# A change to a kernel

A Trainium2 kernel in Tile. Each change is traced through the code before it is run; then its result is given, and at the end why.

## The inputs

From the reference program:

~~~python
kernel_name = 'mk_perceiver_d4_seqx_r4_c9b012'
~~~

The reference program's inputs, by name, type and shape:

~~~text
x: float32 [32, 32, 256]
ctx_768: float32 [32, 257, 192]
L0_xattn_Wq: float32 [256, 256]
L0_xattn_bq: float32 [256]
L0_xattn_Wk: float32 [192, 256]
L0_xattn_bk: float32 [256]
L0_xattn_Wv: float32 [192, 256]
L0_xattn_bv: float32 [256]
L0_xattn_Wo: float32 [256, 256]
L0_xattn_bo: float32 [256]
L0_attn_Wq: float32 [256, 256]
L0_attn_Wk: float32 [256, 256]
L0_attn_Wv: float32 [256, 256]
L0_attn_Wo: float32 [256, 256]
L0_attn_Wqp: float32 [256, 256]
L0_attn_Wkp: float32 [256, 256]
L0_attn_lambda_raw: float32 [16]
L0_ffn_gate_w: float32 [256, 8]
L0_ffn_gate_b: float32 [8]
L0_ffn_w1: float32 [8, 256, 1024]
L0_ffn_b1: float32 [8, 1024]
L0_ffn_w2: float32 [8, 1024, 256]
L0_ffn_b2: float32 [8, 256]
L1_xattn_Wq: float32 [256, 256]
L1_xattn_bq: float32 [256]
L1_xattn_Wk: float32 [192, 256]
L1_xattn_bk: float32 [256]
L1_xattn_Wv: float32 [192, 256]
L1_xattn_bv: float32 [256]
L1_xattn_Wo: float32 [256, 256]
L1_xattn_bo: float32 [256]
L1_attn_w_qkv: float32 [256, 768]
L1_attn_w_out: float32 [256, 256]
L1_attn_b_out: float32 [256]
L1_attn_gamma: float32 [256]
L1_attn_beta: float32 [256]
L1_ffn_gate: float32 [256, 16]
L1_ffn_W1: float32 [16, 256, 512]
L1_ffn_b1: float32 [16, 512]
L1_ffn_W2: float32 [16, 512, 256]
L1_ffn_b2: float32 [16, 256]
L2_xattn_Wq: float32 [256, 512]
L2_xattn_Wk: float32 [192, 512]
L2_xattn_Wv: float32 [192, 512]
L2_xattn_Wo: float32 [512, 256]
L2_xattn_bo: float32 [256]
L2_attn_attention_mask: int32 [4, 512]
L2_attn_ln_attn_g: float32 [256]
L2_attn_ln_attn_b: float32 [256]
L2_attn_Wq: float32 [256, 256]
L2_attn_bq: float32 [256]
L2_attn_Wk: float32 [256, 256]
L2_attn_bk: float32 [256]
L2_attn_Wv: float32 [256, 256]
L2_attn_bv: float32 [256]
L2_attn_ln_conv_g: float32 [256]
L2_attn_ln_conv_b: float32 [256]
L2_attn_conv_w: float32 [256, 64, 4]
L2_attn_conv_b: float32 [256]
L2_attn_ln_boom_g: float32 [256]
L2_attn_ln_boom_b: float32 [256]
L2_attn_Wb: float32 [1024, 256]
L2_attn_bb: float32 [1024]
L2_attn_Wu: float32 [256, 1024]
L2_attn_bu: float32 [256]
L2_ffn_Wr: float32 [256, 8]
L2_ffn_br: float32 [8]
L2_ffn_W1: float32 [8, 256, 256]
L2_ffn_b1: float32 [8, 256]
L2_ffn_W2: float32 [8, 256, 256]
L2_ffn_b2: float32 [8, 256]
L3_xattn_Wq: float32 [256, 256]
L3_xattn_bq: float32 [256]
L3_xattn_Wk: float32 [192, 256]
L3_xattn_bk: float32 [256]
L3_xattn_Wv: float32 [192, 256]
L3_xattn_bv: float32 [256]
L3_attn_Wq: float32 [256, 16, 16]
L3_attn_Wk: float32 [256, 16, 16]
L3_attn_Wv: float32 [256, 16, 16]
L3_attn_Wout: float32 [16, 16, 256]
L3_ffn_qw: float32 [256, 256]
L3_ffn_qb: float32 [256]
L3_ffn_kw: float32 [256, 64]
L3_ffn_kb: float32 [64]
L3_ffn_vw: float32 [256, 64]
L3_ffn_vb: float32 [64]
L3_ffn_ow: float32 [256, 256]
L3_ffn_ob: float32 [256]
L3_ffn_gate_w: float32 [256, 8]
L3_ffn_w1: float32 [8, 256, 512]
L3_ffn_w2: float32 [8, 512, 256]
L3_ffn_norm1_w: float32 [256]
L3_ffn_norm2_w: float32 [256]
~~~

## The kernel

This version passes the check below. Parts that the changes do not touch are left out, as marked.

~~~python
from contextlib import ExitStack
import concourse.bass as bass
import concourse.tile as tile
from concourse import mybir
from concourse.masks import make_identity
from concourse._compat import with_exitstack
F32 = mybir.dt.float32
U32 = mybir.dt.uint32
I32 = mybir.dt.int32
AF = mybir.ActivationFunctionType
ALU = mybir.AluOpType
AX = mybir.AxisListType
# ... lines 13 to 45 left out
class Kernel:
# ... lines 47 to 117 left out
    def setup(self):
# ... lines 119 to 126 left out
        for i in range(NT):
            xi = self.t(self.const, [P, D], f"x{i}")
            nc.sync.dma_start(xi, a["x"][i * P : (i + 1) * P, :])
            self.x.append(xi)
# ... lines 131 to 176 left out
    def part_last(self, g):
        nc = self.nc
        for ctx, last, m in ((self.ctxA, self.lastA, 4), (self.ctxB, self.lastB, 2)):
            v = ctx.rearrange("p (b k) -> p b k", k=LK)[:, g * m : (g + 1) * m, :]
            by = last[:, g * m : (g + 1) * m]
            nc.vector.tensor_copy(by.unsqueeze(2), v[:, :, LK - 1 : LK])
            nc.vector.tensor_tensor(v, v, by.unsqueeze(2).to_broadcast([P, m, LK]), ALU.subtract)
        for odd in range(2):
            r = slice(64 * odd, 64 * odd + 64)
            nc.vector.tensor_copy(
                self.lastZ[r, 4 * g : 4 * g + 4].rearrange("p (i o) -> p o i", o=2)[:, odd], self.lastB[r, 2 * g : 2 * g + 2]
            )
    def made_early(self, L):
        nc, pre = self.nc, f"L{L}_xattn_"
        self.kb, self.vb = (self.t(self.const, [P, 2, B], n, 1) for n in ("kb", "vb"))
        wk, wv = (self.load_wc(self.a[pre + n]) for n in ("Wk", "Wv"))
        def steps(bs, place, queue):
            if bs[0] == 0:
                self.of_last(self.kb, wk, 0, B, pre + "bk")
                yield
            for b0 in bs[::2]:
                pss = [self.mm_ps() for _ in range(2)]
                for f in range(2):
# ... lines 200 to 206 left out
                    if f == 0:
                        yield
                yield
# ... lines 210 to 213 left out
                yield
            if bs[0] == 0:
                self.of_last(self.vb, wv, 0, B, self.value_bias(L))
                yield
# ... lines 218 to 226 left out
            self.mm(ps[:, 0 : b1 - b0], w[:, 1, fs], self.lastZ[:, b0:b1], False, True)
            self.nc.scalar.activation(out[:, f, b0:b1], ps[:, 0 : b1 - b0], AF.Identity, bias=self.col(bias, f))
    def transpose_tile(self, src, dst, c0, gb=None):
        nc = self.nc
        tp = self.tp_ps()
        for c in range(2):
            nc.tensor.transpose(tp[:, c * P : (c + 1) * P], src[:, c * P : (c + 1) * P], self.ident)
        if gb is None:
            self.copy(dst[:, :, c0 : c0 + P], tp[:, 0:256].rearrange("p (c t) -> p c t", c=2))
        else:
            for c in range(2):
                nc.vector.tensor_scalar(
                    dst[:, c, c0 : c0 + P], tp[:, c * P : (c + 1) * P], self.col(gb[0], c), self.col(gb[1], c), ALU.mult, ALU.add
                )
    def norm(self, src, dst=None):
        nc = self.nc
        mv = self.t(self.small, [P, HT, 2], "mv")
        for i in range(HT):
            st = self.t(self.small, [P, 6], "st")
            nc.vector.bn_stats(st, src[i])
            nc.vector.bn_aggr(mv[:, i, :], st)
        rstd = self.rsqrt(mv[:, :, 1], HT, EPS)
        out = []
        for i in range(HT):
            h = dst[i] if dst else self.t(self.act, [P, D], "h", 4)
            nc.vector.tensor_scalar(h, src[i], mv[:, i, 0:1], rstd[:, i : i + 1], ALU.subtract, ALU.mult)
            out.append(h)
        return out
    def norm_half(self, hf, dst=None, gb=None, src=None):
        src = src or self.x
        hT = self.t(self.act, [P, 2, 512], "hT", 3)
        s = slice(hf * HT, (hf + 1) * HT)
        for i, h in enumerate(self.norm(src[s], dst[s] if dst else None)):
            self.transpose_tile(h, hT, i * P, gb)
        return hT
    def norm_T(self, src, dst=None, gb=None):
        return [self.norm_half(hf, dst, gb, src) for hf in range(NH)]
    def project_T(self, dst, hT, w, nc_out, bias=None, func=AF.Identity):
        for f in range(nc_out):
            ps = self.mm_ps()
            for c in range(2):
                self.mm(ps, w[:, c, f * P : (f + 1) * P], hT[:, c, :], c == 0, c == 1)
            if bias is None and func is AF.Identity:
                self.copy(dst[:, f, :], ps)
            elif bias is None:
                self.nc.scalar.activation(dst[:, f, :], ps, func)
            else:
                self.nc.scalar.activation(dst[:, f, :], ps, func, bias=self.col(bias, f))
    def project_out(self, aT, w, n_in):
        ps = self.mm_ps()
        for c in range(n_in):
            self.mm(ps[:, 0:D], aT(c), w[:, c, :], c == 0, c == n_in - 1)
        return ps[:, 0:D]
    def add_row(self, row):
        for i in range(NT):
            self.nc.gpsimd.tensor_tensor(self.x[i], self.x[i], row, ALU.add)
    def softmax_row(self, src, p, g, scale, mx, sm):
        self.nc.scalar.activation(p[:, g, :], src, AF.Exp, bias=mx[:, g : g + 1], scale=scale, accum_out=sm[:, g : g + 1])
    def xattn_heads(self, L, clip=None, ready=False, between=None):
        nc, a, tc = self.nc, self.a, self.tc
        scale = 0.25
        pre = f"L{L}_xattn_"
        wq = self.load_w(a[pre + "Wq"])
        wk, wv = self.load_wc(a[pre + "Wk"]), self.load_wc(a[pre + "Wv"])
        wo = self.load_w(a[pre + "Wo"])
        bo = self.load_row(pre + "bo")
        if L == 0:
            for g in range(2, 8):
                self.load_ctx_group(g, nc.sync)
        with ExitStack() as st:
            outer = st.enter_context(tc.tile_pool(name=f"xo{L}", bufs=2))
            hT = []
            aT = [self.t(outer, [P, 2, 512], "aT", 2) for _ in range(NH)]
            bq = self.t(outer, [P, 2, 2], "bq", 1)
            kb, vb = (self.kb, self.vb) if ready else (self.t(outer, [P, 2, B], n, 1) for n in ("kb", "vb"))
            def queries(pool, hf):
                q = self.t(pool, [P, 2, 16, 2, S], "qx", 2)
                for f in range(2):
                    ps = self.mm_ps()
                    for c in range(2):
# ... lines 307 to 312 stand in the diff
                    hT.append(self.t(self.act, [P, 2, 512], "hT", 3))
                    for i, hi in enumerate(h):
                        tp = self.tp_ps()
                        for c in range(2):
                            nc.tensor.transpose(tp[:, c * P : (c + 1) * P], hi[:, c * P : (c + 1) * P], self.ident)
                        nc.scalar.copy(hT[-1][:, :, i * P : (i + 1) * P], tp[:, 0:256].rearrange("p (c t) -> p c t", c=2))
                turned(self.norm(self.x[half[0]]))
                at = COL_AT[pre + "bq"]
                nc.vector.tensor_tensor(
                    bq, self.cols[:, at].unsqueeze(2).to_broadcast([P, 2, 2]), self.parity.unsqueeze(1).to_broadcast([P, 2, 2]), ALU.mult
                )
                nc.vector.reduce_sum(heads, self.cst("hm16").rearrange("p (r e) -> p r e", e=2), axis=AX.X)
                if between:
# ... lines 326 to 338 stand in the diff
                    nc.vector.tensor_tensor(
                        v[:, f], v[:, f], vb[:, f, hf * 16 : hf * 16 + 16].unsqueeze(2).to_broadcast([P, 16, S]), ALU.add
                    )
            def project(hf):
# ... lines 343 to 349 stand in the diff
                def last_scores(b0, b1):
                    n = b1 - b0
                    if not ready:
                        self.of_last(kb, wk, b0, b1, pre + "bk")
                    prod = self.t(pool, [P, 2, 8, 2, S], "prod", 1)
                    for f in range(2):
                        nc.gpsimd.tensor_tensor(
                            prod[:, f].rearrange("p b e s -> p b (e s)"),
                            qx[b0 // 16][:, f, b0 % 16 : b0 % 16 + n].rearrange("p b e s -> p b (e s)"),
                            kb[:, f, b0:b1].unsqueeze(2).to_broadcast([P, n, 2 * S]), ALU.mult,
                        )
                    yield
                    ps = self.mm_ps()
                    for b in range(n):
                        for f in range(2):
                            self.mm(ps[64 * f : 64 * f + 64, 4 * b : 4 * b + 4], prod[:, f, b, :, :], heads)
                    nc.scalar.activation(
                        last[:, b0 // 2 : b1 // 2].rearrange("p i r o -> p i o r"),
                        ps[:, 0 : 4 * n].rearrange("p (i o r) -> p i o r", o=2, r=4), AF.Copy, scale=scale,
                    )
                    yield
                def keys(i):
                    if ready:
                        kt = self.t(pool, [P, 2, 2, 256], "kt", 3)
                        for o in range(2):
                            nc.sync.dma_start(kt[:, o], self.kT[2 * i + o].rearrange("p (f k) -> p f k", f=2))
                        return kt.rearrange("p o f k -> p f o k")
                    kt = self.t(pool, [P, 2, 2, 256], "kt", 2)
                    pss = [self.mm_ps() for _ in range(2)]
                    for f in range(2):
                        fs, at = slice(f * P, (f + 1) * P), slice(f * 256, f * 256 + 256)
                        for o, ps in enumerate(pss):
                            k0 = (2 * i + o) * LK
                            self.mm(ps[:, at], wk[:, 0, fs], self.ctxA[:, k0 : k0 + 256], True, False)
                        for o, ps in enumerate(pss):
                            r = slice(64 * o, 64 * o + 64)
                            self.mm(ps[:, at], wk[r, 1, fs], self.ctxB[r, i * LK : i * LK + 256], False, True)
                    for o, ps in enumerate(pss):
                        (nc.scalar.copy if o else nc.vector.tensor_copy)(kt[:, :, o], ps.rearrange("p (f k) -> p f k", f=2))
                    return kt
                def values(i):
                    v = self.t(pool, [P, 2, 2, D], "v", 3)
                    pss = [self.mm_ps() for _ in range(2)]
                    for j in range(2):
                        for o, ps in enumerate(pss):
                            k0 = (2 * i + o) * LK + j * P
                            self.mm(ps[:, j * D : (j + 1) * D], self.ctxA[:, k0 : k0 + P], wv[:, 0, :], True, False)
                        for o, ps in enumerate(pss):
                            r, k0 = slice(64 * o, 64 * o + 64), i * LK + j * P
                            self.mm(ps[:, j * D : (j + 1) * D], self.ctxB[r, k0 : k0 + P], wv[r, 1, :], False, True)
                        if j == 1 and ready:
                            yield v
                        if j == 1:
                            for o, ps in enumerate(pss):
                                nc.scalar.copy(v[:, o], ps.rearrange("p (j d) -> p j d", j=2))
                        yield v
                def scores(i, kt):
                    scs = [self.sc_ps(), self.sc_ps()]
                    for o in range(2):
                        for f in range(2):
                            for r in range(4):
                                rs, b = slice(32 * r, 32 * r + 32), 2 * i + o
                                self.mm(
                                    scs[r // 2][64 * f : 64 * f + 64, r % 2, o * 256 : o * 256 + 256],
                                    qx[b // 16][rs, f, b % 16, :, :], kt[rs, f, o, :],
                                )
                    return scs
                def maxima(i, k, sc):
                    less = self.t(self.small, [P, 2, 2], "less")
                    la, mx = (v[:, i, 2 * k : 2 * k + 2, :] for v in (last, most))
                    nc.vector.reduce_max(mx, sc.rearrange("p r (o k) -> p r o k", o=2), axis=AX.X)
                    nc.vector.scalar_tensor_tensor(mx, mx, scale, la, ALU.mult, ALU.add)
                    nc.vector.tensor_tensor(mx, mx, la, ALU.max)
                    nc.vector.tensor_tensor(less, la, mx, ALU.subtract)
                    return less
                def exponentials(i, k, sc, less):
                    p = self.t(pool, [P, 2, 2, 256], "p", 4)
                    for g in range(2):
                        for o in range(2):
                            nc.scalar.activation(
                                p[:, g, o, :], sc[:, g, o * 256 : o * 256 + 256], AF.Exp, bias=less[:, g, o : o + 1], scale=scale,
                                accum_out=sums[:, i, 2 * k + g, o : o + 1],
                            )
                    nc.scalar.activation(less, less, AF.Exp)
                    return p
                def over_sums(i, k, less, p, engines=(nc.vector, nc.gpsimd)):
                    sm = sums[:, i, 2 * k : 2 * k + 2, :]
                    nc.vector.tensor_tensor(sm, sm, less, ALU.add)
                    r = self.t(self.small, [P, 2, 2], "over")
                    nc.vector.reciprocal(r, sm)
                    for g, eng in enumerate(engines):
                        eng.tensor_tensor(p[:, g], p[:, g], r[:, g].unsqueeze(2).to_broadcast([P, 2, 256]), ALU.mult)
                def turn(o, ps_, copies=(nc.vector.tensor_copy,) * 2):
                    pT = self.t(pool, [P, 2, 4, P], "pT", 2)
                    for j in range(2):
                        tp = self.tp_ps()
                        for r in range(4):
                            nc.tensor.transpose(tp[:, r * P : (r + 1) * P], ps_[r // 2][:, r % 2, o, j * P : (j + 1) * P], self.ident)
                        copies[j](pT[:, j].rearrange("p r t -> p (r t)"), tp)
                    return pT
                def weigh(o, pT, v):
                    ps = self.mm_ps()
                    for f in range(2):
                        for j in range(2):
                            for r in range(4):
                                rs = slice(32 * r, 32 * r + 32)
                                self.mm(
                                    ps[rs, f * 64 : f * 64 + 64], v[:, o, j, f * P + 32 * r : f * P + 32 * r + 32],
                                    pT[:, j, r, f * 64 : f * 64 + 64], j == 0, j == 1,
                                )
                    return ps
                def own(b, ps):
                    src = ps[:, 0:P].rearrange("p (f e s) -> p e f s", f=2, e=2)
                    tmp = self.t(pool, [P, 2, S], "own", 2)
                    dst = aT[b // 16].rearrange("p f (b s) -> p f b s", s=S)[:, :, b % 16, :]
                    nc.vector.tensor_scalar(tmp, src[:, 0], self.parity[:, 0:1], None, ALU.mult)
                    nc.vector.scalar_tensor_tensor(dst, src[:, 1], self.parity[:, 1:2], tmp, ALU.mult, ALU.add)
                def of_keys_ready():
                    kts = [keys(0), keys(1)]
                    early = {n: last_scores(b0, b0 + 8) for n, b0 in ((2, 8), (6, 16), (10, 24))}
                    first = last_scores(0, 8)
                    next(first)
                    *_, v = values(0)
                    next(first)
                    done = held = None
                    for i in range(B // 2 + 2):
                        now, more = i < B // 2, i + 1 < B // 2
                        if now:
                            scs = scores(i, kts.pop(0))
                        if i + 2 < B // 2:
                            kts.append(keys(i + 2))
                        if held:
                            o1 = weigh(1, *held[1:])
                        if more:
                            vs = values(i + 1)
                            next(vs)
                        if now:
                            ls = [maxima(i, 0, scs[0])]
                            ps_ = [exponentials(i, 0, scs[0], ls[0])]
                        if held:
                            own(2 * held[0] + 1, o1)
                        if i in early:
# ... lines 492 to 497 stand in the diff
                            next(vs)
                        if now:
                            ps_.append(exponentials(i, 1, scs[1], ls[1]))
                            over_sums(i, 0, ls[0], ps_[0], (nc.gpsimd,) * 2)
                        if done:
                            pT1 = turn(1, done[1], (nc.vector.tensor_copy, nc.scalar.copy))
                        if more:
                            new_v = next(vs)
                        if i in early:
                            next(early[i])
                        if done:
                            o0 = weigh(0, pT0, done[2])
                            own(2 * done[0], o0)
                            held = (done[0], pT1, done[2])
                        else:
                            held = None
                        if now:
                            over_sums(i, 1, ls[1], ps_[1])
                        if i == 9:
                            add_last(0)
                        done = (i, ps_, v) if now else None
                        v = new_v
                    add_last(1)
                def of_keys_made():
                    early = {n: last_scores(b0, b0 + 8) for n, b0 in ((2, 8), (6, 16), (10, 24))}
                    first = last_scores(0, 8)
                    next(first)
                    kt = keys(0)
                    *_, v = values(0)
                    next(first)
                    new_v = v
                    done = held = None
                    for i in range(B // 2 + 2):
                        now, more = i < B // 2, i + 1 < B // 2
                        if now:
                            scs = scores(i, kt)
                        if held:
                            o1 = weigh(1, *held[1:])
                        if now:
                            ls = [maxima(i, 0, scs[0])]
                            ps_ = [exponentials(i, 0, scs[0], ls[0])]
                        if held:
# ... lines 540 to 545 stand in the diff
                            next(early[i])
                        if i in (8, 14):
                            self.of_last(vb, wv, i // 14 * 16, i // 14 * 16 + 16, self.value_bias(L))
                        if i == 9:
                            add_last(0)
                        if done:
                            pT0 = turn(0, done[1])
                        if more:
                            kt = keys(i + 1)
                            vs = values(i + 1)
                            next(vs)
                        if now:
                            ps_.append(exponentials(i, 1, scs[1], ls[1]))
                            over_sums(i, 0, ls[0], ps_[0])
                        if done:
                            pT1 = turn(1, done[1])
                            o0 = weigh(0, pT0, done[2])
                        if i in early:
                            next(early[i])
                        if more:
                            new_v = next(vs)
                        if done:
                            own(2 * done[0], o0)
                            held = (done[0], pT1, done[2])
                        else:
                            held = None
                        if now:
                            over_sums(i, 1, ls[1], ps_[1])
                            done = (i, ps_, v)
                            v = new_v
                        else:
                            done = None
                        if i == 10 and not clip:
                            project(0)
# ... lines 580 to 586 stand in the diff
                    junk = self.t(pool, [P, 128], "junk", 1)
                    flat = lambda v: v.rearrange("p i r o -> p (i r o)")
                    for n, (v, by, op) in enumerate(((most, clip, ALU.is_le), (most, 200.0 - clip, ALU.is_ge), (sums, 3e38, ALU.is_le))):
                        nc.vector.tensor_scalar(junk, flat(v), by, 0.0, op, ALU.add, accum_out=good[:, n : n + 1])
                    nc.vector.reduce_sum(good[:, 3:4], good[:, 0:3], axis=AX.X)
                    ps = self.mm_ps()
                    self.mm(ps[:, 0:1], self.ones, good[:, 3:4])
                    flag = self.tu(self.small, [P, 1], "flag", 1)
                    nc.vector.tensor_scalar(flag, ps[:, 0:1], 3.0 * P * 128 - 0.5, None, ALU.is_lt)
            if clip:
                again = nc.values_load(flag[0:1, 0:1], min_val=0, max_val=1, skip_runtime_bounds_check_because="a comparison's result")
                with tc.If(again > 0), tc.tile_pool(name=f"xg{L}", bufs=2) as pool:
                    self.xattn_guarded(pool, [queries(pool, hf) for hf in range(NH)], kb, wk, wv, aT, clip)
                    for hf in range(NH):
                        add_last(hf)
                project(0)
            project(1)
    def xattn_guarded(self, pool, qx, kb, wk, wv, aT, clip):
        nc = self.nc
        scale = 0.25
        guard = self.nan_guard(wv, pool)
        def keys_values(i):
            bs = (2 * i, 2 * i + 1)
            rows = (slice(0, 64), slice(64, P))
            kts = [self.t(pool, [P, 2, LK], "kt", 4) for _ in bs]
            vs = [self.t(pool, [P, 2, D], "v", 4) for _ in bs]
            for f in range(2):
                fs = slice(f * P, (f + 1) * P)
                pss = [self.mm_ps() for _ in bs]
                for b, ps in zip(bs, pss):
                    self.mm(ps[:, 0:LK], wk[:, 0, fs], self.ctxA[:, b * LK : (b + 1) * LK], True, False)
                for r, ps in zip(rows, pss):
                    self.mm(ps[:, 0:LK], wk[r, 1, fs], self.ctxB[r, i * LK : (i + 1) * LK], False, True)
                for b, ps, kt in zip(bs, pss, kts):
                    nc.scalar.activation(kt[:, f, :], ps[:, 0:LK], AF.Identity, bias=kb[:, f, b : b + 1])
            pss = [self.mm_ps() for _ in bs]
            for j in range(2):
                for b, ps in zip(bs, pss):
                    k0 = b * LK + j * P
                    self.mm(ps[:, j * D : (j + 1) * D], self.ctxA[:, k0 : k0 + P], wv[:, 0, :], True, False)
                for r, ps in zip(rows, pss):
                    k0 = i * LK + j * P
                    self.mm(ps[:, j * D : (j + 1) * D], self.ctxB[r, k0 : k0 + P], wv[r, 1, :], False, True)
            for ps, v in zip(pss, vs):
                self.copy(v, ps.rearrange("p (j d) -> p j d", j=2))
            return kts, vs
        def front(b, kt):
            q = qx[b // 16]
            out = []
            scs = [self.sc_ps(), self.sc_ps()]
            for f in range(2):
                for r in range(4):
                    rs = slice(32 * r, 32 * r + 32)
                    self.mm(scs[r // 2][64 * f : 64 * f + 64, r % 2, 0:LK], q[rs, f, b % 16, :, :], kt[rs, f, :])
            for k, sc in enumerate(scs):
                p = self.t(pool, [P, 2, LK], "p", 4)
                mx = self.t(self.small, [P, 2], "mx")
                sm = self.t(self.small, [P, 2], "sm")
                src = sc[:, :, 0:LK]
                src = guard["clip"](2 * b + k, src, p, clip / scale, mx)
                nc.vector.tensor_scalar(mx, mx, -scale, None, ALU.mult)
                for g in range(2):
                    self.softmax_row(src[:, g, :], p, g, scale, mx, sm)
                nc.vector.reciprocal(sm, sm)
                nc.vector.tensor_scalar(p[:, 0, 0:256], p[:, 0, 0:256], sm[:, 0:1], None, ALU.mult)
                nc.gpsimd.tensor_tensor(p[:, 1, 0:256], p[:, 1, 0:256], sm[:, 1:2].to_broadcast([P, 256]), ALU.mult)
                out.append(p)
            return out
        def back(b, ps_, v, o):
            pT = self.t(pool, [P, 2, 4, P], "pT", 2)
            for j in range(2):
                tp = self.tp_ps()
                for r in range(4):
                    nc.tensor.transpose(tp[:, r * P : (r + 1) * P], ps_[r // 2][:, r % 2, j * P : (j + 1) * P], self.ident)
                self.copy(pT[:, j], tp.rearrange("p (r t) -> p r t", r=4))
            for f in range(2):
                for j in range(2):
                    for r in range(4):
                        rs = slice(32 * r, 32 * r + 32)
                        out = o[rs, (b % 2 * 2 + f) * 64 : (b % 2 * 2 + f + 1) * 64]
# ... lines 667 to 674 left out
        before = None
# ... lines 676 to 690 left out
    def value_bias(self, L):
        return "L1_xattn_bv_" if L else "L0_xattn_bv"
# ... lines 693 to 761 left out
    def xattn_turned(self):
# ... lines 763 to 767 left out
        with ExitStack() as st:
# ... lines 769 to 778 left out
            def queries(n, f, uA, uB):
                ts = slice(n % 2 * TQ, n % 2 * TQ + TQ)
                ps = self.mm_ps()
                for c in range(2):
                    self.mm(ps[:, 0:TQ], wq[:, c, f * P : (f + 1) * P], hT[n // 2][:, c, ts], c == 0, c == 1)
                q = self.t(pool, [P, TQ], "q", 2)
                nc.scalar.copy(q, ps[:, 0:TQ])
                yield
                ps = self.sc_ps()
                for e, es in enumerate(heads):
                    self.mm(ps[:, e, 0:TQ], wkT[es, f, 0:P], q[es, :])
                for o in range(2):
                    for e, es in enumerate(heads):
                        qs = q[es, :].rearrange("p (i o s) -> p o i s", o=2, s=S)[:, o]
                        self.mm(ps[64 * o : 64 * o + 64, e, TQ : TQ + P], wkT[es, f, P:DC], qs)
                hs = slice(2 * f, 2 * f + 2)
                nc.vector.tensor_copy(uB[:, :, hs, :].rearrange("p b e s -> p e b s"), ps[:, :, TQ : TQ + P].rearrange("p e (b s) -> p e b s", s=S))
                nc.scalar.copy(uA[:, :, hs, :].rearrange("p b e s -> p e b s"), ps[:, :, 0:TQ].rearrange("p e (b s) -> p e b s", s=S))
                yield
# ... lines 798 to 846 left out
            def values(n, uA, uB):
# ... lines 848 to 863 left out
                yield
                ps = [self.project_out(lambda c: oT[:, c, t * P : (t + 1) * P], wo, 4) for t in range(2)]
                yield
                for t in range(2):
                    self.onto_x(2 * n + t, ps[t])
                yield
            eng = mybir.EngineType
            with tc.manual_schedule(engines={eng.PE, eng.DVE, eng.Activation}):
                us = [fresh()]
                first = [queries(0, f, *us[0]) for f in range(4)]
                next(first[0])
                for f in range(4):
                    if f < 3:
                        next(first[f + 1])
                    next(first[f])
                before = None
                vals = None
                for m in range(NQ * 4 + 4):
# ... lines 882 to 887 left out
                    if now and n + 1 < NQ:
                        if i == 0:
                            us.append(fresh())
                        more = queries(n + 1, i, *us[n + 1])
                        next(more)
# ... lines 893 to 900 left out
                    if now:
                        less.append(maxima(sc[:, 1, :]))
                        got.append(exponentials(sc[:, 1, :], less[1]))
                    if i == 1 and n >= 1:
                        next(vals)
                    if more:
                        next(more)
                    if now:
                        over_sums(*got[0], less[0])
                    if i == 2 and n >= 1:
                        next(vals)
                    if before:
                        means(before[0], before[1], *us[before[0]], rows, pTs)
                    if i == 2 and n >= 1:
                        next(vals)
# ... lines 916 to 1030 left out
    def attention(self, pool, wv, bv, wo, soften, causal, end):
# ... lines 1032 to 1077 left out
        before = []
        def step(*args):
# ... lines 1080 to 1082 left out
            if got:
                before.append(got)
# ... lines 1085 to 1124 left out
    def l0_attn(self):
# ... lines 1126 to 1135 left out
        with ExitStack() as st:
# ... lines 1137 to 1143 left out
            def phases(n):
# ... lines 1145 to 1158 left out
                yield parts
# ... lines 1160 to 1163 left out
                yield
                for k, name in enumerate(("Wqp", "Wkp")):
                    nc.scalar.activation(th[:, k], project(name), AF.Tanh)
                yield
# ... lines 1168 to 1170 left out
                yield
# ... lines 1172 to 1176 left out
                yield
                nc.scalar.activation(amp, amp, AF.Ln)
                yield
                nc.gpsimd.tensor_tensor(amp, amp, more, ALU.add)
                nc.scalar.activation(more, amp, AF.Square)
                yield
# ... lines 1183 to 1190 left out
                yield
# ... lines 1192 to 1195 left out
                for back in (back_q, *back_k):
# ... lines 1197 to 1199 left out
                    by.append(ps.rearrange("p (f t) -> p f t", f=2))
                yield
# ... lines 1202 to 1205 left out
                yield
# ... lines 1207 to 1210 left out
                yield
# ... lines 1212 to 1218 left out
                yield
            def attend(n, i, parts):
# ... lines 1221 to 1237 left out
                yield
# ... lines 1239 to 1248 left out
                yield
                nc.scalar.activation(p, p, AF.Exp, scale=0.25)
                yield
# ... lines 1252 to 1254 left out
                yield
                pT = self.t(pool, [P, 512], "spT", 2)
                nc.vector.transpose(pT, p.rearrange("p h k -> p (h k)"))
                yield
# ... lines 1259 to 1265 left out
                yield
# ... lines 1267 to 1273 left out
                yield
                ps = self.project_out(lambda c: oT[:, c, :], w["Wo"], 2)
                yield
                self.onto_x(2 * n + i, ps)
                yield
# ... lines 1279 to 1281 left out
            with tc.manual_schedule(engines={eng.PE, eng.DVE, eng.Activation}):
                def step(*gs):
                    for g in gs:
                        if g is not None:
                            next(g, None)
                ph = phases(0)
                parts = [next(ph)]
                step(ph, ph, fl, ph, fl)
                hT.append(self.norm_half(1))
                step(fl, ph, fl, ph, fl)
                nx = phases(1)
                parts.append(next(nx))
                step(fl, ph, fl, nx, ph, fl, nx, ph, fl, nx, ph, fl, nx, ph, fl, nx, fl, ph, fl)
                before = None
                for n in range(NQ):
# ... lines 1297 to 1304 left out
                    if n + 2 < NQ:
                        nx = phases(n + 2)
                        parts.append(next(nx))
# ... lines 1308 to 1395 left out
    def top(self, pool, lg, E, k, before=None):
# ... lines 1397 to 1408 left out
        before = self.t(pool, [P, n, E], "top_n", 1) if before is None else before
        nc.vector.reduce_sum(before, gt, axis=AX.X)
# ... lines 1411 to 1451 left out
        before = None
# ... lines 1453 to 1481 left out
        r.lg, r.comb, r.rank, r.before, r.kept = (self.t(pool, W, n, 1) for n in ("lg", "comb", "rank", "before", "kept"))
# ... lines 1483 to 1494 left out
        rank, before = r.rank[:, half, :], r.before[:, half, :]
# ... lines 1496 to 1512 left out
        to = self.t(pool, W, "pl_to", 1)
# ... lines 1514 to 1579 left out
    def experts(self, pool, r, H, w1, w2, b1, func, acc, b2=None):
# ... lines 1581 to 1618 left out
        def numbers():
# ... lines 1620 to 1623 left out
            number.append(e)
# ... lines 1625 to 1648 left out
        for s in range(2):
            numbers()
            firsts.append(load_first(s))
            if s == 0:
                seconds.append(load_second(s))
        for s in range(2):
            xss.append(load_rows(s))
        seconds.append(load_second(1))
        before = None
        for s, (nj, n) in enumerate(r.caps):
            rows = nj * n
            xs, (wa, b1s, b2r), wb = xss[s], firsts[s], seconds[s]
            if s + 2 < E:
                numbers()
                xss.append(load_rows(s + 2))
# ... lines 1664 to 1693 left out
            if s + 2 < E:
                firsts.append(load_first(s + 2))
                seconds.append(load_second(s + 2))
# ... lines 1697 to 1728 left out
    def l0_ffn(self):
        a, tc = self.a, self.tc
        net = (1024, a["L0_ffn_w1"], a["L0_ffn_w2"], "L0_ffn_b1", AF.Gelu, self.x, a["L0_ffn_b2"])
        with tc.tile_pool(name="f0r", bufs=1) as outer:
# ... lines 1733 to 1736 left out
            for hf in range(NH):
                half = slice(hf * HT, (hf + 1) * HT)
                hT.append(self.norm_half(hf, r.h))
# ... lines 1740 to 1759 left out
    def l1(self):
        a, tc = self.a, self.tc
        net = (512, a["L1_ffn_W1"], a["L1_ffn_W2"], "L1_ffn_b1", AF.Relu, self.x, a["L1_ffn_b2"])
        with tc.tile_pool(name="f1r", bufs=1) as outer:
# ... lines 1764 to 1769 left out
            def done(hf):
                half = slice(hf * HT, (hf + 1) * HT)
                hT.append(self.norm_half(hf, r.h))
# ... lines 1773 to 1799 left out
    def l2_attn(self):
# ... lines 1801 to 1805 left out
        with ExitStack() as st:
# ... lines 1807 to 1843 left out
            for t in range(NT):
                got = []
                for w, n in ((wq, "bq"), (wk, "bk"), (wv, "bv")):
# ... lines 1847 to 1851 left out
                    got.append(o)
# ... lines 1853 to 1883 left out
    def l3_ffn(self):
# ... lines 1885 to 1889 left out
        with tc.tile_pool(name="f3r", bufs=1) as outer:
# ... lines 1891 to 1898 left out
            def done(hf):
# ... lines 1900 to 1902 left out
                hT2.append(t)
# ... lines 1904 to 1999 left out
~~~

## The check

Each version is built for the chip and then run in the instruction-level simulator with its race detector on. The run must end, and the outputs must be finite and agree with the reference within bounds. A version can fail by a data race, a semaphore race, a deadlock, NaN or inf, wrong values, a read of memory that it has not written, or a refusal by the build. The simulator fills memory that was never written with NaN and refuses most reads of bytes that still belong to an earlier tile. Tile gives a tile its slot at its first write; tiles of one tag take their slots in the order in which the code first writes them, while other ready work may be reordered; a deadlock over slots is found when the kernel is built. The race detector takes semaphore waits and drains, with what follows from them, as order. Queue order serves between TensorE's matmuls and transposes, except in the row-tile case below; on another engine it does not order a compute instruction's write after an earlier compute instruction's read, whatever the distance. It also counts as data races, when nothing orders them, two engines on one PSUM bank and 32-partition quadrant, reads included; two matmuls from different row tiles of one tiling mode into one bank and quadrant; and two Pool instructions in which different Q7 cores both read or both write the same 16 partitions, the cores being counted from each operand's start partition. A wait on an engine's compute instruction covers its earlier compute instructions. Most reads of SBUF or PSUM bytes last written under another tensor's name are refused, padding included.

## Change 1, to the kernel above

~~~diff
--- before.py
+++ after.py
@@ -307,6 +307,7 @@
                         self.mm(ps, wq[:, c, f * P : (f + 1) * P], hT[hf][:, c, :], c == 0, c == 1)
                     self.parted(q, f, ps, self.col(pre + "bq", f), bq[:, f, 1:2])
                 return q
+            qx = []
             def head(pool):
                 half = [slice(hf * HT, (hf + 1) * HT) for hf in range(NH)]
                 def turned(h):
@@ -326,13 +327,14 @@
                     between()
                 if L == 0:
                     self.part_last(0)
+                    self.part_last(1)
+                qx.append(queries(pool, 0))
                 h = self.norm(self.x[half[1]])
                 self.add_row(bo)
-                q0 = queries(pool, 0)
+                yield
                 turned(h)
-                if L == 0:
-                    self.part_last(1)
-                return [q0, queries(pool, 1)]
+                qx.append(queries(pool, 1))
+                yield
             def add_last(hf):
                 v = aT[hf].rearrange("p f (b s) -> p f b s", s=S)
                 for f in range(2):
@@ -343,7 +345,6 @@
                 for i in range(HT):
                     self.onto_x(hf * HT + i, self.project_out(lambda c: aT[hf][:, c, i * P : (i + 1) * P], wo, 2))
             with tc.tile_pool(name=f"xa{L}", bufs=2) as pool:
-                qx = []
                 W = [P, B // 2, 4, 2]
                 last, most, sums = (self.t(pool, W, n, 1) for n in ("last", "most", "sums"))
                 heads = self.t(pool, [P, 4], "heads", 1)
@@ -492,6 +493,8 @@
                             next(early[i])
                         if now:
                             ls.append(maxima(i, 1, scs[1]))
+                        if i == 0:
+                            next(both)
                         if done:
                             pT0 = turn(0, done[1], (nc.scalar.copy, nc.vector.tensor_copy))
                         if more:
@@ -540,6 +543,8 @@
                             own(2 * held[0] + 1, o1)
                         if now:
                             ls.append(maxima(i, 1, scs[1]))
+                        if i == 0:
+                            next(both)
                         if L == 0 and i in (0, 1, 3, 4, 6, 7):
                             self.part_last(2 + i - i // 3)
                         if i in early:
@@ -580,7 +585,8 @@
                     add_last(1)
                 eng = mybir.EngineType
                 with tc.manual_schedule(engines={eng.PE, eng.DVE, eng.Activation}):
-                    qx += head(pool)
+                    both = head(pool)
+                    next(both)
                     (of_keys_ready if ready else of_keys_made)()
                 if clip:
                     good = self.t(self.small, [P, 4], "good", 1)
~~~

### Trace

1. The hunks in order.
   - Hunk 1: `qx = []` moves above `head`.
   - Hunk 2: `head` becomes a generator. `part_last(1)` comes before `queries(pool, 0)`, which comes before the second `norm`. `turned(h)` and `queries(pool, 1)` follow the first yield. Touched: `qx`, `h`, `hT`, `bq`, the `tp_ps` and `mm_ps` tiles, ctx and last columns.
   - Hunk 3: the old `qx = []` goes.
   - Hunks 4 and 5: `next(both)` at i == 0 after `maxima(i, 1, scs[1])`, in both key loops.
   - Hunk 6: `both = head(pool)` and `next(both)` replace `qx += head(pool)`.

2. Does the Python bind? `head` only calls `qx.append`, so `qx` is the enclosing list that `last_scores` and `scores` also read. `both` is assigned in the enclosing function before either loop function is called. There are two yields and two `next` calls, so no StopIteration arises. The guarded branch builds its own list and passes it, so it does not depend on this one. Closed by the trailing `yield`.

3. Who reads `qx[1]`, and when? `scores(i)` uses `b // 16` with b = 2i + o. Trip 0 has b = 0, 1 and trip 7 has b = 14, 15, both entry 0. Trip 8 has b = 16, the first use of entry 1 by `scores`. The early dictionary has `(6, 16)`, so `last_scores(16, 24)` first runs at i = 6, and generators do not execute at creation. `first` uses b0 = 0, and trip 2 uses b0 = 8 with columns 8 to 15 of entry 0. Entry 1 is appended at trip 0. The last loop trips, 16 and 17, have `now` false and call no scores. Closed.

4. Are the operands of `queries(pool, 0)` written? `hT[0]` comes from the first `turned`, and `bq` from the vector product above `between()`. Both precede it. `queries(pool, 1)` reads `hT[1]`, appended by `turned(h)` directly before. Closed by that order.

5. Do the four `h` tiles of the second half survive until trip 0? The tag has 4 buffers and `norm` makes HT tiles. `hT` holds 512 columns in blocks of 128, so HT = 4. Their first writes wait for the first half's transposes, already issued on PE. Between the norm and `turned(h)`, the code runs `add_row`, `last_scores`, `keys`, `values`, `scores(0)`, `maxima` and `exponentials`, and none of them names tag "h". `mv` and the reciprocal deviation are consumed inside `norm`. `hT` has 3 buffers for two entries. No slot is taken from under a live tile.

6. Does `add_row(bo)` spoil `h`? It writes x on Pool after `self.norm(self.x[half[1]])` has been traced, and `h` is a separate tile. Tile records the write after the reads of x. The later `turned` reads only `h`. Values are unchanged.

7. `part_last(1)` sooner: g = 1 covers ctxA entries 4 to 7 and two entries per half of ctxB. `first` needs entries 0 to 7 for `of_last(kb, wk, 0, 8, ...)`, so g = 0 and 1 must both be done, and they are. The DVE may stall longer on the load of group 1. That load is a DMA into ctx and depends on no printed later DVE instruction. Groups 2 to 7 still come at trips 0, 1, 3, 4, 6, 7 as `2 + i - i // 3` = 2, 3, 4, 5, 6, 7. The pair `keys(1)` needs, entries 2 and 3, belongs to group 0. Closed.

8. PSUM slots in `of_keys_made` at trip 0: `values(0)` was exhausted, so its two `mm_ps` tiles are copied out. `held` is None. Only `scs[1]` waits for its exponentials, and nothing on PE needs its slot before `scores(1)`. `turned` takes `tp_ps` tiles one after another, each freed by `nc.scalar.copy`. `queries` takes two `mm_ps` tiles in turn. No wait points forward.

9. The same in `of_keys_ready` is harder. Before `next(both)`, `vs = values(i + 1); next(vs)` has opened two `mm_ps` tiles. Their j = 1 matmuls come later on PE, and their copies are later still on ACT. PE, DVE and ACT are in manual order. Would `queries` find a third slot? With only two slots its first matmul would wait for a release that stands behind it: a deadlock. The definition of `mm_ps` is left out, so its count must come from the passing code.

10. Evidence is in `of_keys_made`. `next(vs)` leaves two tiles open with j = 1 unissued, then `o0 = weigh(0, pT0, done[2])` takes another `mm_ps` tile before `new_v = next(vs)`. Under the same manual order, two slots would deadlock at trip 1, the first with `done`. At trip 2 the early score tile comes as well. It can reuse the slot of `o0`, which `own` frees on DVE without needing ACT or later PE work, but it cannot reuse the two open ones. So the count is at least three, and a free slot is taken out of turn rather than in rotation. The `L == 0` lines in that loop show that it is the loop of layer 0.

11. Does that fit the banks? `sc_ps` tiles are indexed [P, 2, 512], two banks each in fp32, and two are live together, which makes four of the eight. Four remain: three for `mm_ps` and one for `tp_ps`, or a shared four. With three, the `queries` tile for f = 0 takes the third slot, `parted` reads it, and f = 1 takes it again. `parted` is left out, but its printed operands are q, ps, a column and `bq`, all ready. Before it DVE has only `maxima` on finished scores, and ACT only `exponentials(0, 0)` and the `turned` copies. With a shared four, the two open tiles leave two for the transposes and then the queries. No cycle in either case, assuming the same PSUM allocation in both loops.

12. Do the inserted matmuls disturb the open accumulation of `values(1)`? Its j = 0 groups are complete, and the new tiles are other live tiles, so they lie in other banks. The Trainium skill's page on PSUM limits what `first_mm` clears to the bank and quadrants written, and only bits are cleared. Bank separation also avoids a collision between `parted` or the ACT copies and PE writes.

13. Ordering of the new neighbours: in `of_keys_made` PE now goes from 32-row score matmuls to full transposes into a different tile. `hT[1]` written by ACT and then read by PE is a tracked dependency across engines, as is `qx[1]` into PE at trip 8 and into Pool at trip 6. Tile supplies these waits, and no manual semaphore or critical section is involved. Shapes and tags are unchanged, so SBUF does not grow.

14. Weighing: the riskiest new access is the `mm_ps` tile of `queries(pool, 1)` in the ready loop while `values(1)` holds two. It closes on `o0 = weigh(0, pT0, done[2])` standing before `new_v = next(vs)` in the passing made loop, which shows a third slot. Every other consumer of `qx[1]` comes at trip 6 or later. What remains uncertain is the unseen PSUM definition and `parted`. The forecast is that the version passes.

Verdict before the run: it passes the check (chance of passing: 88 in 100).

### Result

The version passed the check. It also gave the right result on a Trainium2 chip.

## Why change 1 passed

A near version read memory that it had not written, or went out of bounds:

~~~text
RuntimeError: Attempt to read data for sbuf tensor lastA_58_156 (id: 28) accessed memory that's partially uninitialized
~~~

From that version to this one:

~~~diff
--- before.py
+++ after.py
@@ -328,12 +328,11 @@
                 if L == 0:
                     self.part_last(0)
+                    self.part_last(1)
+                qx.append(queries(pool, 0))
                 h = self.norm(self.x[half[1]])
                 self.add_row(bo)
-                qx.append(queries(pool, 0))
                 yield
                 turned(h)
                 qx.append(queries(pool, 1))
-                if L == 0:
-                    self.part_last(1)
                 yield
             def add_last(hf):
~~~

For layer 0 the weak place is the first stretch of `of_keys_made`. `first = last_scores(0, 8)` and `next(first)` stand before the loop and call `self.of_last(kb, wk, b0, b1, pre + "bk")` for entries 0 to 8 exclusive. `part_last(g)` fills `last[:, g * m : (g + 1) * m]`, with m = 4 for `lastA`: g = 0 writes columns 0 to 3, g = 1 writes 4 to 7. Both must therefore run before the generator's first `yield`. The version has `self.part_last(0)` and `self.part_last(1)` there.

The near version put `self.part_last(1)` after that `yield`, beside the second `queries`. It then ran only at the resumption in trip 0, after `next(first)`. Its message, a read of `lastA_58_156` that is "partially uninitialized", fits columns 0 to 3 written and 4 to 7 not. The message names no reader. It is likely `of_last`, whose printed line reads the sibling `self.lastZ[:, b0:b1]`; its `lastA` line is left out. Tile orders a read after writes already traced; it cannot supply a write that the code issues later. The rule comes from the code and the message.

Moving the second `queries` across the `yield` is harmless: `scores` first needs entry 1 of `qx` at trip 8, and `last_scores(16, 24)` needs it at trip 6.

The trace in hindsight. The forecast was right. Step 7 decided it: it names entries 0 to 7 for `first` and finds groups 0 and 1 both done. No step that the verdict rests on is false, but step 10 overreaches: the early score tile at trip 2 could also take a fourth slot, so it does not follow that a free slot is taken out of turn. Step 14 ranks an `mm_ps` slot as the riskiest access, while the near version broke on the fill that step 7 closed. Steps 10 and 11 infer at least three slots from the passing loop, with `mm_ps`, `tp_ps` and the pools left out; `parted` is unseen too. The pass settles that no slot cycle arises in the build, not how many slots exist. Recounted: groups 2 to 7 fall at trips 0, 1, 3, 4, 6, 7, and `last_scores(8, 16)` at trip 2 finds groups 2 and 3 filled.

To carry over. When a helper becomes a generator resumed inside a loop, list the column ranges each part fills and check that every consumer called before the resumption, such as a prologue call over entries 0 to 7, finds all of its range already written.
